# Post-LN block: gated chunked linear attention and block-quantised gated FFN

A Trainium2 kernel in raw Bass, and a series of changes to it. Each change is traced through the code, then its result is given.

The kernel handles 32 token tiles as 8 groups in `attention_steps` and as 16 pairs in `ffn_steps`, both software-pipelined over double-buffered slots. For each group the tensor engine projects and scores, the scalar engine evaluates the exponentials and logarithms, the vector engine scans `log_inv` into `cum` and masks, and the gpsimd engine scales `u_sb` and normalises. `judge_reach` compares the 64-token spans of `cum` and the gate sizes with `SPAN_MAX`. If a limit is exceeded, `if_too_far` recomputes attention with a direct scan over 64 state rows per group and runs the feed-forward part again through `second_run`. All order between engines comes from the named semaphores, with counts written out by hand.

## The inputs

The reference program's inputs, by name, type and shape:

~~~text
L0_attn_x: float32 [16, 256, 128]
L0_attn_Wq: float32 [128, 128]
L0_attn_Wk: float32 [128, 128]
L0_attn_Wv: float32 [128, 128]
L0_attn_Wo: float32 [128, 128]
L0_attn_W_gamma: float32 [2, 64]
L0_attn_b_gamma: float32 [2, 64]
L0_attn_W_lambda: float32 [2, 64]
L0_attn_b_lambda: float32 [2, 64]
L0_ffn_w_gate: float32 [352, 128]
L0_ffn_w_up: float32 [352, 128]
L0_ffn_w_down: float32 [128, 352]
~~~

## The kernel

This version passes the check below. Parts that the changes do not touch are left out, as marked.

~~~python
from contextlib import ExitStack
import concourse.bass as bass
from concourse import mybir
ALU = mybir.AluOpType
ACT = mybir.ActivationFunctionType
AX = mybir.AxisListType
F32 = mybir.dt.float32
I32 = mybir.dt.int32
P = 128
BATCH, T, D = 16, 256, 128
H, DK = 2, 64
FF = 352
BLK = 16
TILES = BATCH * T // P
GT = 4
GW = GT * P
GROUPS = TILES // GT
SEQ = GW // T
PT = 2
PAIRS = TILES // PT
CH = [(0, P), (P, P), (2 * P, FF - 2 * P)]
FB = FF // BLK
DB = D // BLK
HW = PT * FF
NW = HW + PT * D
HB = HW // BLK
NB = NW // BLK
LN_EPS = 1e-5
NORM_MAX = 1e12
LOG_GAIN = 2.0 ** 20
LOG_FLOOR = 2.0 ** -62
EXP_BITS = 0x7F800000
ROUND_GAIN = 1.5 * 2.0 ** 22
SIXTH = (1.0 + 2.0 ** -22) / 6.0
SCALE_MIN = 1e-12
MID = P // 2 - 1
MARKS = 2 * GT
SPAN_MAX = 64.0
def postln_block(nc, xT_d, x_d, wqkv_d, wo_d, gates_d, wg_d, wu_d, wd_d, const_d, out_d):
    ctx = ExitStack()
    with ctx:
        def sb(name, shape, dt=F32):
            return ctx.enter_context(nc.sbuf_tensor(name, shape, dt))
        def sem(name):
            return ctx.enter_context(nc.semaphore(name))
        wqkv = sb("wqkv", [P, 3, P])
        wo = sb("wo", [P, P])
        gates = sb("gates", [P, 4])
        neg_gates = sb("neg_gates", [P, 4])
        consts = sb("consts", [P, 3, P])
        ident, head_ones, causal = consts[:, 0, :], consts[:, 1, :], consts[:, 2, :]
        ones = sb("ones", [P, T])
        log_floor = sb("log_floor", [P, 1])
        norm_bias = sb("norm_bias", [P, 1])
        zero = sb("zero", [P, 1])
        half = sb("half", [P, GT])
        eps = sb("eps", [P, GT])
# ... lines 58 to 66 left out
        wdT = sb("wdT", [P, 3, P])
        xT = sb("xT", [P, GROUPS, GW])
        x = sb("x", [P, TILES, P])
        x1 = x
        q_sb = sb("q_sb", [P, 2, GW])
        v_sb = sb("v_sb", [P, 2, GW])
        k_sq = sb("k_sq", [P, GW])
        ss_log = sb("ss_log", [P, GW])
        k_rn = sb("k_rn", [P, GW])
        kn = sb("kn", [P, 2, GW])
        e_lam = sb("e_lam", [P, GW])
        e_gam = sb("e_gam", [P, GW])
        one_plus = sb("one_plus", [P, GW])
        inv_rho = sb("inv_rho", [P, GW])
        log_inv = sb("log_inv", [P, GW])
        rho = sb("rho", [P, GW])
        cum = sb("cum", [P, GW])
        cent = sb("cent", [P, GW])
        gap = sb("gap", [P, SEQ])
        marks = sb("marks", [P, GROUPS * MARKS])
        spans = sb("spans", [P, GROUPS * MARKS])
        reach = sb("reach", [P, 3])
        reach_gain = sb("reach_gain", [P, 3])
        abs_gates = sb("abs_gates", [P, 4])
        gate_reach = sb("gate_reach", [P, 2])
        far = sb("far", [P, 1])
        y_sum = sb("y_sum", [P, GW])
        row_sel = sb("row_sel", [P, P])
        fold = sb("fold", [P, DK])
        too_far = sb("too_far", [1, 1], I32)
        anchor = sb("anchor", [P, SEQ])
        grow = sb("grow", [P, GW])
        fall = sb("fall", [P, 2, GW])
        wr = sb("wr", [P, GW])
        u_sb = sb("u_sb", [P, 2, SEQ, 3, P])
        uT = sb("uT", [P, 2, SEQ, 3, P])
        a_sb = sb("a_sb", [P, 2, 2 * SEQ, 3, P])
        yT = sb("yT", [P, 2, GW])
        res = sb("res", [P, 2, GT, P])
        stats = sb("stats", [P, GT, 6])
        mv = sb("mv", [P, 2, GT, 2])
# ... lines 108 to 130 left out
        ps = ctx.enter_context(nc.psum_tensor("ps", [P, 8, 512], F32))
# ... lines 132 to 141 left out
        names = """loaded_w loaded_c loaded_x0 loaded_x1 loaded_xr loaded_xtok loaded_ffn pads setup
            k_proj q_proj v_proj k_summed scored u_turned y_summed o_proj
            q_copied k_squared ss_logged k_rnormed lam_exp gam_exp inv_logged rho_done fall_done grow_done
            anchored crossed u_copied
            k_normed plus_one inv_done cum_done centred gapped written u_grown u_moved v_copied masked y_done
            res_done stat_done agg_done eps_added rstd_done shifted x1_done
            w_amax w_sc w_pd w_iv w_nrm w_ex w_cc w_sum w_rnd w_qd w_turned w_copied
# ... lines 149 to 151 left out
            stored_a stored_b
            marked spanned reached gate_reached judged counted far_known
            slow_x slow_proj slow_sq slow_ss slow_log slow_rn slow_kn slow_exp slow_plus slow_inv slow_rho
            slow_wr slow_zero slow_sel slow_rows slow_in slow_state slow_prod slow_sum slow_y slow_out
            slow_res slow_stat slow_agg slow_eps slow_pow slow_shift slow_x1""".split()
        S = {n: sem(n) for n in names}
        first_run = {}
        def after(eng, name, count):
            if isinstance(count, int) and count <= 0:
                return
            eng.wait_ge(S[name], count + first_run.get(name, 0))
        def cols(buf, p):
            return buf[:, p, :]
        def blocks(ap):
            return ap.rearrange("p (b k) -> p b k", k=BLK)
        def over_blocks(scales):
            n = scales.shape[-1]
            return scales.unsqueeze(2).to_broadcast([P, n, BLK])
        def attention_steps(eng, step):
            for j in range(4):
                step(j, j % 2, j // 2)
            with eng.Fori(2, GROUPS // 2) as i:
                step(2 * i, 0, i)
                step(2 * i + 1, 1, i)
            for j in range(GROUPS, GROUPS + 2):
                step(j, j % 2, j // 2)
        def live(j, lag):
            return not isinstance(j, int) or lag <= j < GROUPS + lag
        def ffn_steps(eng, step):
            for j in range(8):
                step(j, j % 2, j // 2)
            with eng.Fori(4, PAIRS // 2) as i:
                step(2 * i, 0, i)
                step(2 * i + 1, 1, i)
            for j in range(PAIRS, PAIRS + 6):
                step(j, j % 2, j // 2)
        def live2(j, lag):
            return not isinstance(j, int) or lag <= j < PAIRS + lag
        def batch(j):
            return (0 if live2(j, 2) else HW), (NW if live2(j, 0) else HW)
        def second_run(eng, step):
            first_run.update({"x_turned": PAIRS, "x_copied": PAIRS, "gate_up": 2 * PAIRS, "siluted": PAIRS,
                              "hidden": PAIRS, "amaxed": 2 * PAIRS, "scaled": PAIRS + 2, "padded": PAIRS + 2,
                              "inverted": PAIRS + 2, "normed": 2 * PAIRS, "exp_cut": PAIRS + 2,
                              "magic": PAIRS + 2, "summed": PAIRS + 2, "rounded": PAIRS + 2,
                              "quantised": PAIRS + 2, "h_turned": PAIRS, "h_copied": 2 * PAIRS, "down": PAIRS,
                              "res2_done": PAIRS, "stat2_done": PAIRS, "agg2_done": PAIRS, "eps2_added": PAIRS,
                              "rstd2_done": PAIRS, "shift2_done": PAIRS, "normed2": PAIRS,
                              "stored_a": 8 * PAIRS, "stored_b": 8 * PAIRS})
            ffn_steps(eng, step)
            first_run.clear()
        def if_too_far(eng):
            eng.wait_ge(S["far_known"], 1)
            return eng.If(eng.value_load(too_far[0:1, 0:1]) > 0)
        def rounding(j):
            return not isinstance(j, int) or 0 <= j < PAIRS + 2
# ... lines 208 to 224 left out
            def step(j, p, i):
                if not live2(j, 6):
                    return
                g = j - 6
                after(sp, "normed2", g + 1)
                dst = out_d[bass.ts(g, PT * P), :].rearrange("(t p) d -> p t d", p=P)
                sp.dma_start(dst, y_out[:, p]).then_inc(S[("stored_a", "stored_b")[p]], 16)
# ... lines 232 to 240 left out
        def _(pe):
            pe.wait_ge(S["loaded_w"], 48)
            pe.wait_ge(S["loaded_c"], 16)
            def scores(g, p, s):
                after(pe, "v_copied", g + 1)
                after(pe, "q_copied", g + 1)
                for hd in range(H):
                    n, rows = H * s + hd, slice(DK * hd, DK * hd + DK)
                    after(pe, "crossed", 4 * (g - 1) + n + 1)
                    pe.matmul(ps_a[n][:, 0:2 * P], v_sb[rows, p, s * T:s * T + P],
                              q_sb[rows, p, s * T:(s + 1) * T], start=True, stop=True)
                for hd in range(H):
                    n, rows = H * s + hd, slice(DK * hd, DK * hd + DK)
                    pe.matmul(ps_a[n][:, 2 * P:3 * P], v_sb[rows, p, s * T + P:(s + 1) * T],
                              q_sb[rows, p, s * T + P:(s + 1) * T], start=True, stop=True).then_inc(S["scored"], 1)
            def step(j, p, i):
                o = p ^ 1
                if live(j, 2):
                    g = j - 2
                    after(pe, "u_copied", 2 * (g + 1))
                    after(pe, "crossed", 4 * (g + 1))
                    for s in range(SEQ):
                        for hd in range(H):
                            rows = slice(DK * hd, DK * hd + DK)
# ... lines 265 to 294 left out
                if live(j, 1):
                    after(pe, "u_moved", j)
                    for s in range(SEQ):
                        after(pe, ("y_done", "res_done")[s], j - 1)
                        for b in range(3):
# ... lines 300 to 363 left out
            with if_too_far(pe):
                pe.wait_ge(S["slow_x"], 16)
                with pe.Fori(0, GROUPS) as g:
# ... lines 367 to 373 left out
                    with pe.Fori(0, DK) as n:
                        pe.wait_ge(S["slow_sel"], g * DK + n + 1)
                        pe.wait_ge(S["slow_prod"], g * DK + n + 1)
                        pe.matmul(ps[:, 4, :], row_sel[:, :], v_sb[:, 0, :], start=True, stop=True)
                        pe.matmul(ps[:, 5, :], row_sel[:, :], q_sb[:, 0, :], start=True, stop=True).then_inc(S["slow_rows"], 1)
                    pe.wait_ge(S["slow_y"], g + 1)
                    for t in range(GT):
# ... lines 381 to 386 left out
        def _(act):
# ... lines 388 to 390 left out
            def cross(g, p, units):
                for n in units:
                    after(act, "masked", 4 * g + n + 1)
                    nc.scalar.copy(a_sb[:, p, n, 1, :], ps_a[n][:, P:2 * P]).then_inc(S["crossed"], 1)
            def step(j, p, i):
                o = p ^ 1
                if live(j, 1):
                    g = j - 1
                    after(act, "q_proj", g + 1)
                    after(act, "scored", 4 * (g - 1))
                    nc.scalar.copy(cols(q_sb, o), ps_q).then_inc(S["q_copied"], 1)
                    after(act, "k_normed", g + 1)
                    after(act, "plus_one", g)
                    nc.scalar.activation(e_lam[:, :], cols(kn, o), ACT.Exp, scale=gates[:, 0:1],
                                         bias=gates[:, 1:2]).then_inc(S["lam_exp"], 1)
                    after(act, "inv_done", g)
                    nc.scalar.activation(e_gam[:, :], cols(kn, o), ACT.Exp, scale=neg_gates[:, 2:3],
                                         bias=neg_gates[:, 3:4]).then_inc(S["gam_exp"], 1)
                    after(act, "inv_done", g + 1)
                    after(act, "cum_done", 2 * g)
                    nc.scalar.activation(log_inv[:, :], inv_rho[:, :], ACT.Ln, bias=zero[:, 0:1]).then_inc(S["inv_logged"], 1)
                    after(act, "inv_logged", g + 1)
                    after(act, "written", g)
                    nc.scalar.activation(rho[:, :], log_inv[:, :], ACT.Exp, scale=-1.0,
                                         bias=zero[:, 0:1]).then_inc(S["rho_done"], 1)
                    after(act, "y_summed", g - 1)
                    cross(g, o, (0, 1))
                if live(j, 0):
                    after(act, "k_proj", j + 1)
                    after(act, "k_summed", j)
                    nc.scalar.activation(k_sq[:, :], ps_k, ACT.Square).then_inc(S["k_squared"], 1)
                if live(j, 1):
                    after(act, "centred", g + 1)
                    after(act, "u_grown", g)
                    nc.scalar.activation(grow[:, :], cent[:, :], ACT.Exp, bias=zero[:, 0:1]).then_inc(S["grow_done"], 1)
                    after(act, "gapped", g + 1)
                    after(act, "u_moved", g)
                    nc.scalar.activation(anchor[:, :], gap[:, :], ACT.Exp, bias=zero[:, 0:1]).then_inc(S["anchored"], 1)
# ... lines 429 to 441 left out
                if live(j, 1):
                    g = j - 1
                    after(act, "y_summed", g - 1)
                    for s in range(SEQ):
                        after(act, "u_turned", 2 * g + s + 1)
                        nc.scalar.copy(uT[:, o, s].rearrange("p b t -> p (b t)"), ps_u[s]).then_inc(S["u_copied"], 1)
            attention_steps(act, step)
            act.wait_ge(S["w_turned"], 1)
            nc.scalar.copy(wgT[:, :], ps[:, 4, 0:FF]).then_inc(S["w_copied"], 1)
            nc.scalar.copy(wuT[:, :], ps[:, 5, 0:FF]).then_inc(S["w_copied"], 1)
            def step2(j, p, i):
                o = p ^ 1
                if live2(j, 2):
                    g = j - 2
                    after(act, "x_turned", g + 1)
                    after(act, "gate_up", 2 * (g - 1))
                    nc.scalar.copy(xqT[:, p].rearrange("p t k -> p (t k)"), ps_xt).then_inc(S["x_copied"], 1)
                if live2(j, 4):
                    g = j - 4
                    after(act, "h_turned", g + 1)
                    after(act, "down", g - 1)
                    nc.scalar.copy(hqT[:, p, 0:2].rearrange("p c t k -> p (c t k)"), ps_ht[:, 0, :]).then_inc(S["h_copied"], 1)
                    rows = CH[2][1]
                    nc.scalar.copy(hqT[0:rows, p, 2].rearrange("p t k -> p (t k)"),
                                   ps_ht[0:rows, 1, 0:PT * P]).then_inc(S["h_copied"], 1)
                if live2(j, 2):
                    g = j - 2
                    after(act, "gate_up", 2 * g + 1)
                    after(act, "hidden", g - 1)
                    nc.scalar.activation(silu[:, p], ps_g, ACT.Silu).then_inc(S["siluted"], 1)
                if live2(j, 6):
                    g = j - 6
                    after(act, "shift2_done", g + 1)
                    after(act, ("stored_a", "stored_b")[p], 16 * (i - 3))
                    for t in range(PT):
                        last = nc.scalar.activation(y_out[:, p, t, :], res2[:, p, t, :], ACT.Identity,
                                                    scale=rstd2[:, p, t:t + 1], bias=shift2[:, p, t:t + 1])
                    last.then_inc(S["normed2"], 1)
            ffn_steps(act, step2)
            with if_too_far(act):
                nc.scalar.preload_act_table_set("natural_log_exp_and_others")
                with act.Fori(0, GROUPS) as g:
                    act.wait_ge(S["slow_proj"], g + 1)
                    nc.scalar.activation(k_sq[:, :], ps[:, 0, :], ACT.Square).then_inc(S["slow_sq"], 1)
                    nc.scalar.copy(q_sb[:, 0, :], ps[:, 1, :])
                    act.wait_ge(S["slow_ss"], g + 1)
                    nc.scalar.activation(ss_log[:, :], ps[:, 3, :], ACT.Ln, scale=LOG_GAIN,
                                         bias=log_floor[:, 0:1]).then_inc(S["slow_log"], 1)
                    act.wait_ge(S["slow_log"], g + 1)
                    nc.scalar.activation(k_rn[:, :], ss_log[:, :], ACT.Exp, scale=-0.5,
                                         bias=norm_bias[:, 0:1]).then_inc(S["slow_rn"], 1)
                    act.wait_ge(S["slow_kn"], g + 1)
                    nc.scalar.activation(e_lam[:, :], kn[:, 0, :], ACT.Exp, scale=gates[:, 0:1], bias=gates[:, 1:2])
                    nc.scalar.activation(e_gam[:, :], kn[:, 0, :], ACT.Exp, scale=neg_gates[:, 2:3],
                                         bias=neg_gates[:, 3:4]).then_inc(S["slow_exp"], 1)
                act.wait_ge(S["slow_x1"], GROUPS + 1)
                second_run(act, step2)
        @block.vector
        def _(dve):
            v = nc.vector
            v.memset(w_raw[64:P, 2, :], 0.0)
            v.memset(w_raw[64:P, 5, :], 0.0)
            v.memset(w_raw[:, 8, FF - 2 * P:P], 0.0).then_inc(S["pads"], 1)
            v.memset(ones[:, :], 1.0)
            v.memset(log_floor[:, :], LOG_FLOOR)
            v.memset(norm_bias[:, :], 10.0 * 0.6931471805599453)
            v.memset(zero[:, :], 0.0)
            v.memset(half[:, :], -0.5)
            v.memset(eps[:, :], LN_EPS)
            v.memset(reach_gain[:, 0:1], 1.0)
            v.memset(reach_gain[:, 1:2], 0.8)
            v.memset(reach_gain[:, 2:3], SPAN_MAX / 10.0)
            dve.wait_ge(S["loaded_w"], 48)
            v.tensor_scalar(neg_gates[:, :], gates[:, :], -1.0, None, ALU.mult).then_inc(S["setup"], 1)
            dve.wait_ge(S["setup"], 1)
            dve.wait_ge(S["loaded_c"], 16)
            def quantise_weights():
                dve.wait_ge(S["loaded_ffn"], 80)
                raw = w_raw[:, :, :].rearrange("p c k -> p (c k)")
                qn = w_q[:, :, :].rearrange("p c k -> p (c k)")
                tt = w_t[:, :, :].rearrange("p c k -> p (c k)")
                cc = w_c[:, :, :].rearrange("p c k -> p (c k)")
                v.tensor_reduce(w_pad[:, :], blocks(raw), AX.X, ALU.max, apply_absolute_value=True).then_inc(S["w_amax"], 1)
                dve.wait_ge(S["w_amax"], 1)
                v.tensor_scalar(w_scale[:, :], w_pad[:, :], 1.0 / 6.0, SCALE_MIN, ALU.mult, ALU.max).then_inc(S["w_sc"], 1)
                v.tensor_scalar(w_pad[:, :], w_pad[:, :], SIXTH, SCALE_MIN, ALU.mult, ALU.max).then_inc(S["w_pd"], 1)
                dve.wait_ge(S["w_pd"], 1)
                v.reciprocal(w_inv[:, :], w_pad[:, :]).then_inc(S["w_iv"], 1)
                dve.wait_ge(S["w_iv"], 1)
                v.tensor_tensor(blocks(raw), blocks(raw), over_blocks(w_inv[:, :]), ALU.mult).then_inc(S["w_nrm"], 1)
                dve.wait_ge(S["w_nrm"], 1)
                v.tensor_scalar(tt.bitcast(I32), raw.bitcast(I32), EXP_BITS, None, ALU.bitwise_and).then_inc(S["w_ex"], 1)
                dve.wait_ge(S["w_ex"], 1)
                v.tensor_scalar(cc, tt, ROUND_GAIN, ROUND_GAIN, ALU.mult, ALU.max).then_inc(S["w_cc"], 1)
                dve.wait_ge(S["w_cc"], 1)
                v.tensor_tensor(tt, cc, raw, ALU.add).then_inc(S["w_sum"], 1)
                dve.wait_ge(S["w_sum"], 1)
                v.tensor_tensor(raw, tt, cc, ALU.subtract).then_inc(S["w_rnd"], 1)
                dve.wait_ge(S["w_rnd"], 1)
                dve.wait_ge(S["w_sc"], 1)
                v.tensor_tensor(blocks(qn), blocks(raw), over_blocks(w_scale[:, :]), ALU.mult).then_inc(S["w_qd"], 1)
            def judge_reach():
                dve.wait_ge(S["marked"], GROUPS)
                m3 = marks[:, :].rearrange("p (s h) -> p s h", h=4)
                s3 = spans[:, :].rearrange("p (s h) -> p s h", h=4)
                v.tensor_copy(s3[:, :, 0], m3[:, :, 0])
                v.tensor_tensor(s3[:, :, 1:4], m3[:, :, 1:4], m3[:, :, 0:3], ALU.subtract).then_inc(S["spanned"], 1)
                dve.wait_ge(S["spanned"], 1)
                v.tensor_tensor(m3[:, :, 0], s3[:, :, 1], s3[:, :, 2], ALU.add).then_inc(S["spanned"], 1)
                v.tensor_reduce(reach[:, 0:1], spans[:, :], AX.X, ALU.max).then_inc(S["reached"], 1)
                dve.wait_ge(S["spanned"], 2)
                v.tensor_reduce(reach[:, 1:2], m3[:, :, 0], AX.X, ALU.max).then_inc(S["reached"], 1)
                v.tensor_tensor(abs_gates[:, :], gates[:, :], neg_gates[:, :], ALU.max).then_inc(S["gate_reached"], 1)
                dve.wait_ge(S["gate_reached"], 1)
                v.tensor_tensor(gate_reach[:, 0:1], abs_gates[:, 0:1], gates[:, 1:2], ALU.add)
                v.tensor_tensor(gate_reach[:, 1:2], abs_gates[:, 2:3], gates[:, 3:4], ALU.subtract).then_inc(S["gate_reached"], 1)
                dve.wait_ge(S["gate_reached"], 2)
                v.tensor_reduce(reach[:, 2:3], gate_reach[:, :], AX.X, ALU.max).then_inc(S["reached"], 1)
                dve.wait_ge(S["reached"], 3)
                v.tensor_tensor(reach[:, :], reach[:, :], reach_gain[:, :], ALU.mult).then_inc(S["reached"], 1)
                dve.wait_ge(S["reached"], 4)
                v.tensor_reduce(far[:, :], reach[:, :], AX.X, ALU.max).then_inc(S["reached"], 1)
                dve.wait_ge(S["reached"], 5)
                v.tensor_scalar(far[:, :], far[:, :], SPAN_MAX, None, ALU.is_gt).then_inc(S["judged"], 1)
            def mask(g, p, units):
                for n in units:
                    after(dve, "scored", 4 * g + n + 1)
                    pair = ps_a[n].rearrange("p (b t) -> p b t", b=3)[:, 0:3:2, :]
                    v.tensor_tensor(a_sb[:, p, n, 0:3:2, :], pair, causal.unsqueeze(1).to_broadcast([P, 2, P]),
                                    ALU.mult).then_inc(S["masked"], 1)
            def step(j, p, i):
                o = p ^ 1
                if live(j, 1):
# ... lines 575 to 581 left out
                    after(dve, "scored", 4 * (g - 1))
                    v.tensor_copy(cols(v_sb, o), ps_v).then_inc(S["v_copied"], 1)
                    after(dve, "lam_exp", g + 1)
                    v.tensor_scalar(one_plus[:, :], e_lam[:, :], 1.0, None, ALU.add).then_inc(S["plus_one"], 1)
                    after(dve, "plus_one", g + 1)
                    after(dve, "gam_exp", g + 1)
                    after(dve, "inv_logged", g)
                    v.scalar_tensor_tensor(out=inv_rho[:, :], in0=e_gam[:, :], scalar=1.0, in1=one_plus[:, :],
                                           op0=ALU.add, op1=ALU.mult).then_inc(S["inv_done"], 1)
                if live(j, 2):
                    g = j - 2
# ... lines 593 to 597 left out
                if live(j, 1):
                    g = j - 1
                    after(dve, "inv_logged", g + 1)
                    for s in range(SEQ):
                        seq = slice(s * T, (s + 1) * T)
                        v.tensor_tensor_scan(cum[:, seq], ones[:, :], log_inv[:, seq], 0.0,
                                             ALU.mult, ALU.add).then_inc(S["cum_done"], 1)
                    after(dve, "y_summed", g - 1)
                    mask(g, o, (0, 1))
                    after(dve, "cum_done", 2 * (g + 1))
                    c3 = cum[:, :].rearrange("p (t k) -> p t k", k=P)
                    x3 = cent[:, :].rearrange("p (t k) -> p t k", k=P)
                    after(dve, "fall_done", g)
                    v.tensor_tensor(x3, c3, c3[:, :, MID:MID + 1].to_broadcast([P, GT, P]),
                                    ALU.subtract).then_inc(S["centred"], 1)
                    after(dve, "anchored", g)
                    v.tensor_tensor(gap[:, :], c3[:, 0:GT:2, MID], c3[:, 1:GT:2, MID],
                                    ALU.subtract).then_inc(S["gapped"], 1)
                    v.tensor_copy(marks[:, bass.ts(g, MARKS)], cum[:, MID:GW:P // 2]).then_inc(S["marked"], 1)
                    after(dve, "rho_done", g + 1)
                    after(dve, "u_grown", g)
                    v.scalar_tensor_tensor(out=wr[:, :], in0=rho[:, :], scalar=-1.0, in1=cols(kn, o),
                                           op0=ALU.add, op1=ALU.mult).then_inc(S["written"], 1)
                if live(j, 2):
                    g = j - 2
# ... lines 623 to 625 left out
                    v.tensor_tensor(res[:, p].rearrange("p t d -> p (t d)"),
                                    x[:, bass.ts(g, GT), :].rearrange("p t d -> p (t d)"), ps_o,
                                    ALU.add).then_inc(S["res_done"], 1)
                if live(j, 1):
                    mask(j - 1, o, (2,))
# ... lines 631 to 651 left out
            def step2(j, p, i):
                o = p ^ 1
                if live2(j, 5):
# ... lines 655 to 657 left out
                    v.tensor_tensor(res2[:, o].rearrange("p t d -> p (t d)"),
                                    x1[:, bass.ts(g, PT), :].rearrange("p t d -> p (t d)"), ps_dn,
                                    ALU.add).then_inc(S["res2_done"], 1)
                if live2(j, 2):
                    g = j - 2
# ... lines 663 to 672 left out
                if rounding(j - 1):
# ... lines 674 to 680 left out
                    v.tensor_tensor(b_round[:, o, lo:hi], b_sum[:, o, lo:hi], b_magic[:, o, lo:hi],
                                    ALU.subtract).then_inc(S["rounded"], 1)
                if live2(j, 5):
                    g = j - 5
# ... lines 685 to 695 left out
                if rounding(j):
# ... lines 697 to 702 left out
                    if live2(j, 0):
                        v.tensor_reduce(block_max[:, HB:NB], blocks(src), AX.X, ALU.max,
                                        apply_absolute_value=True).then_inc(S["amaxed"], 1)
                    if live2(j, 2):
                        after(dve, "hidden", b - 1)
                        v.tensor_reduce(block_max[:, 0:HB], blocks(hidden[:, :]), AX.X, ALU.max,
                                        apply_absolute_value=True).then_inc(S["amaxed"], 1)
                    done = b + 1 if isinstance(b, int) and b < 2 else 2 * b
# ... lines 711 to 714 left out
                    v.tensor_scalar(block_scale[:, p, bl:bh], block_max[:, bl:bh], 1.0 / 6.0, SCALE_MIN,
                                    ALU.mult, ALU.max).then_inc(S["scaled"], 1)
                    v.tensor_scalar(block_max[:, bl:bh], block_max[:, bl:bh], SIXTH, SCALE_MIN,
                                    ALU.mult, ALU.max).then_inc(S["padded"], 1)
                    after(dve, "padded", b + 1)
                    v.reciprocal(block_inv[:, bl:bh], block_max[:, bl:bh]).then_inc(S["inverted"], 1)
# ... lines 721 to 729 left out
                    v.tensor_scalar(b_exp[:, p, lo:hi].bitcast(I32), b_norm[:, p, lo:hi].bitcast(I32), EXP_BITS, None,
                                    ALU.bitwise_and).then_inc(S["exp_cut"], 1)
                    after(dve, "exp_cut", b + 1)
                    v.tensor_scalar(b_magic[:, p, lo:hi], b_exp[:, p, lo:hi], ROUND_GAIN, ROUND_GAIN,
                                    ALU.mult, ALU.max).then_inc(S["magic"], 1)
                if live2(j, 5):
                    g = j - 5
                    after(dve, "rstd2_done", g + 1)
                    after(dve, "normed2", g - 1)
                    v.scalar_tensor_tensor(out=shift2[:, o, :], in0=mv2[:, o, :, 0], scalar=-1.0, in1=rstd2[:, o, :],
                                           op0=ALU.mult, op1=ALU.mult).then_inc(S["shift2_done"], 1)
            ffn_steps(dve, step2)
            with if_too_far(dve):
                v.memset(one_plus[:, :], 0.0).then_inc(S["slow_prod"], 1)
                with dve.Fori(0, GROUPS) as g:
                    dve.wait_ge(S["slow_rn"], g + 1)
                    v.scalar_tensor_tensor(out=kn[:, 0, :], in0=k_rn[:, :], scalar=NORM_MAX, in1=ps[:, 0, :],
                                           op0=ALU.min, op1=ALU.mult).then_inc(S["slow_kn"], 1)
                    v.tensor_copy(v_sb[:, 0, :], ps[:, 2, :])
                    dve.wait_ge(S["slow_exp"], g + 1)
                    v.tensor_scalar(one_plus[:, :], e_lam[:, :], 1.0, None, ALU.add).then_inc(S["slow_plus"], 1)
                    dve.wait_ge(S["slow_plus"], g + 1)
                    v.scalar_tensor_tensor(out=inv_rho[:, :], in0=e_gam[:, :], scalar=1.0, in1=one_plus[:, :],
                                           op0=ALU.add, op1=ALU.mult).then_inc(S["slow_inv"], 1)
                    dve.wait_ge(S["slow_inv"], g + 1)
                    v.reciprocal(rho[:, :], inv_rho[:, :]).then_inc(S["slow_rho"], 1)
                    dve.wait_ge(S["slow_rho"], g + 1)
                    v.scalar_tensor_tensor(out=wr[:, :], in0=rho[:, :], scalar=-1.0, in1=kn[:, 0, :],
                                           op0=ALU.add, op1=ALU.mult).then_inc(S["slow_wr"], 1)
                    dve.wait_ge(S["slow_wr"], g + 1)
                    v.memset(y_sum[:, :], 0.0).then_inc(S["slow_sum"], 1)
                    with dve.Fori(0, DK) as n:
                        dve.wait_ge(S["slow_rows"], g * DK + n + 1)
                        v.tensor_tensor(inv_rho[:, :], wr[:, :], ps[:, 4, :], ALU.mult).then_inc(S["slow_in"], 1)
                        dve.wait_ge(S["slow_in"], g * DK + n + 1)
                        for s in range(SEQ):
                            seq = slice(s * T, (s + 1) * T)
                            sc = v.tensor_tensor_scan(cum[:, seq], rho[:, seq], inv_rho[:, seq], 0.0, ALU.mult, ALU.add)
                        sc.then_inc(S["slow_state"], 1)
                        dve.wait_ge(S["slow_state"], g * DK + n + 1)
                        v.tensor_tensor(cent[:, :], cum[:, :], ps[:, 5, :], ALU.mult).then_inc(S["slow_prod"], 1)
                        dve.wait_ge(S["slow_prod"], g * DK + n + 2)
                        dve.wait_ge(S["slow_sum"], g * (DK + 1) + n + 1)
                        v.tensor_tensor(y_sum[:, :], y_sum[:, :], cent[:, :], ALU.add).then_inc(S["slow_sum"], 1)
                    dve.wait_ge(S["slow_sum"], (g + 1) * (DK + 1))
                    v.tensor_scalar(yT[:, 0, :], y_sum[:, :], -1.0, None, ALU.mult).then_inc(S["slow_y"], 1)
                    dve.wait_ge(S["slow_out"], g + 1)
                    v.tensor_tensor(res[:, 0].rearrange("p t d -> p (t d)"),
                                    x[:, bass.ts(g, GT), :].rearrange("p t d -> p (t d)"), ps[:, 6, :],
                                    ALU.add).then_inc(S["slow_res"], 1)
                    dve.wait_ge(S["slow_res"], g + 1)
                    for t in range(GT):
# ... lines 782 to 792 left out
        def _(pool):
            gp = nc.gpsimd
            pool.wait_ge(S["setup"], 1)
            def step(j, p, i):
                o = p ^ 1
                if live(j, 1):
# ... lines 799 to 801 left out
                    after(pool, "u_turned", 2 * (g - 1))
                    for s in range(SEQ):
                        seq = slice(s * T, (s + 1) * T)
                        last = gp.tensor_tensor(u_sb[:, o, s, 0:3:2, :], wr[:, seq].rearrange("p (b t) -> p b t", b=2),
# ... lines 806 to 809 left out
                    gp.tensor_tensor(u_sb[:, o, :, 1, :], u_sb[:, o, :, 0, :],
                                     anchor[:, :].unsqueeze(2).to_broadcast([P, SEQ, P]), ALU.mult).then_inc(S["u_moved"], 1)
                if live(j, 2):
                    g = j - 2
                    after(pool, "agg_done", g + 1)
                    gp.tensor_tensor(var_eps[:, p, :], mv[:, p, :, 1], eps[:, :], ALU.add).then_inc(S["eps_added"], 1)
                    gp.tensor_tensor(shifted[:, p], res[:, p], mv[:, p, :, 0:1].to_broadcast([P, GT, P]),
                                     ALU.subtract).then_inc(S["shifted"], 1)
                    after(pool, "eps_added", g + 1)
                    gp.tensor_tensor(rstd[:, p, :], var_eps[:, p, :], half[:, :], ALU.pow).then_inc(S["rstd_done"], 1)
# ... lines 820 to 825 left out
            def step2(j, p, i):
# ... lines 827 to 836 left out
                if live2(j, 5):
                    g = j - 5
                    after(pool, "agg2_done", g + 1)
                    gp.tensor_tensor(var_eps2[:, o, :], mv2[:, o, :, 1], eps[:, 0:PT], ALU.add).then_inc(S["eps2_added"], 1)
                    after(pool, "eps2_added", g + 1)
                    after(pool, "normed2", g - 1)
                    gp.tensor_tensor(rstd2[:, o, :], var_eps2[:, o, :], half[:, 0:PT], ALU.pow).then_inc(S["rstd2_done"], 1)
                if rounding(j):
# ... lines 845 to 847 left out
                    gp.tensor_tensor(b_sum[:, p, lo:hi], b_magic[:, p, lo:hi], b_norm[:, p, lo:hi],
                                     ALU.add).then_inc(S["summed"], 1)
            ffn_steps(pool, step2)
            with if_too_far(pool):
                gp.tensor_tensor(fold[:, :], ident[:, 0:DK], ident[:, DK:P], ALU.add).then_inc(S["slow_zero"], 1)
                pool.wait_ge(S["slow_zero"], 1)
                gp.memset(var_eps[:, 0, :], 0.0).then_inc(S["slow_x1"], 1)
                with pool.Fori(0, GROUPS) as g:
# ... lines 856 to 860 left out
                    pool.wait_ge(S["slow_agg"], g + 1)
                    gp.tensor_tensor(var_eps[:, 0, :], mv[:, 0, :, 1], eps[:, :], ALU.add).then_inc(S["slow_eps"], 1)
                    gp.tensor_tensor(shifted[:, 0], res[:, 0], mv[:, 0, :, 0:1].to_broadcast([P, GT, P]),
                                     ALU.subtract).then_inc(S["slow_shift"], 1)
                    pool.wait_ge(S["slow_eps"], g + 1)
                    gp.tensor_tensor(rstd[:, 0, :], var_eps[:, 0, :], half[:, :], ALU.pow).then_inc(S["slow_pow"], 1)
# ... lines 867 to 873 left out
def kernel(**inputs):
# ... lines 875 to 877 left out
    def arr(name):
        return np.asarray(inputs[name])
# ... lines 880 to 900 left out
    args = [nc.dram_tensor(n, a.shape, mybir.dt.from_np(a.dtype), kind="ExternalInput").ap() for n, a in arrays.items()]
    args.append(nc.dram_tensor("out", (BATCH * T, D), F32, kind="ExternalOutput").ap())
# ... lines 903 to 906 left out
~~~

## The check

Each version is built for the chip and then run in the instruction-level simulator with its race detector on. The run must end, and the outputs must be finite and agree with the reference within bounds. A version can fail by a data race (a PSUM bank conflict among them), a semaphore race, a deadlock, NaN or inf, wrong values, a read of memory that it has not written, or a refusal by the build. The simulator fills memory that was never written with NaN and refuses most reads of bytes that still belong to an earlier tile.

## Change 1, to the kernel above

~~~diff
--- before.py
+++ after.py
@@ -35,7 +35,10 @@
 SCALE_MIN = 1e-12
 MID = P // 2 - 1
 MARKS = 2 * GT
+CUM_MAX = 76.0
 SPAN_MAX = 64.0
+PAIR_MAX = 75.0
+GATE_MAX = 10.0
 def postln_block(nc, xT_d, x_d, wqkv_d, wo_d, gates_d, wg_d, wu_d, wd_d, const_d, out_d):
     ctx = ExitStack()
     with ctx:
@@ -82,11 +85,13 @@
         rho = sb("rho", [P, GW])
         cum = sb("cum", [P, GW])
         cent = sb("cent", [P, GW])
+        gap_tail = sb("gap_tail", [P, SEQ])
         gap = sb("gap", [P, SEQ])
+        cum_max = sb("cum_max", [P, P])
         marks = sb("marks", [P, GROUPS * MARKS])
         spans = sb("spans", [P, GROUPS * MARKS])
-        reach = sb("reach", [P, 3])
-        reach_gain = sb("reach_gain", [P, 3])
+        reach = sb("reach", [P, 4])
+        reach_gain = sb("reach_gain", [P, 4])
         abs_gates = sb("abs_gates", [P, 4])
         gate_reach = sb("gate_reach", [P, 2])
         far = sb("far", [P, 1])
@@ -407,7 +412,7 @@
                     nc.scalar.activation(e_gam[:, :], cols(kn, o), ACT.Exp, scale=neg_gates[:, 2:3],
                                          bias=neg_gates[:, 3:4]).then_inc(S["gam_exp"], 1)
                     after(act, "inv_done", g + 1)
-                    after(act, "cum_done", 2 * g)
+                    after(act, "cum_done", g)
                     nc.scalar.activation(log_inv[:, :], inv_rho[:, :], ACT.Ln, bias=zero[:, 0:1]).then_inc(S["inv_logged"], 1)
                     after(act, "inv_logged", g + 1)
                     after(act, "written", g)
@@ -482,8 +487,9 @@
                 nc.scalar.preload_act_table_set("natural_log_exp_and_others")
                 with act.Fori(0, GROUPS) as g:
                     act.wait_ge(S["slow_proj"], g + 1)
+                    nc.scalar.copy(q_sb[:, 0, :], ps[:, 1, :])
+                    nc.scalar.copy(v_sb[:, 0, :], ps[:, 2, :])
                     nc.scalar.activation(k_sq[:, :], ps[:, 0, :], ACT.Square).then_inc(S["slow_sq"], 1)
-                    nc.scalar.copy(q_sb[:, 0, :], ps[:, 1, :])
                     act.wait_ge(S["slow_ss"], g + 1)
                     nc.scalar.activation(ss_log[:, :], ps[:, 3, :], ACT.Ln, scale=LOG_GAIN,
                                          bias=log_floor[:, 0:1]).then_inc(S["slow_log"], 1)
@@ -503,14 +509,15 @@
             v.memset(w_raw[64:P, 5, :], 0.0)
             v.memset(w_raw[:, 8, FF - 2 * P:P], 0.0).then_inc(S["pads"], 1)
             v.memset(ones[:, :], 1.0)
+            v.memset(cum_max[:, :], CUM_MAX)
             v.memset(log_floor[:, :], LOG_FLOOR)
             v.memset(norm_bias[:, :], 10.0 * 0.6931471805599453)
             v.memset(zero[:, :], 0.0)
             v.memset(half[:, :], -0.5)
             v.memset(eps[:, :], LN_EPS)
             v.memset(reach_gain[:, 0:1], 1.0)
-            v.memset(reach_gain[:, 1:2], 0.8)
-            v.memset(reach_gain[:, 2:3], SPAN_MAX / 10.0)
+            v.memset(reach_gain[:, 1:3], SPAN_MAX / PAIR_MAX)
+            v.memset(reach_gain[:, 3:4], SPAN_MAX / GATE_MAX)
             dve.wait_ge(S["loaded_w"], 48)
             v.tensor_scalar(neg_gates[:, :], gates[:, :], -1.0, None, ALU.mult).then_inc(S["setup"], 1)
             dve.wait_ge(S["setup"], 1)
@@ -745,7 +752,6 @@
                     dve.wait_ge(S["slow_rn"], g + 1)
                     v.scalar_tensor_tensor(out=kn[:, 0, :], in0=k_rn[:, :], scalar=NORM_MAX, in1=ps[:, 0, :],
                                            op0=ALU.min, op1=ALU.mult).then_inc(S["slow_kn"], 1)
-                    v.tensor_copy(v_sb[:, 0, :], ps[:, 2, :])
                     dve.wait_ge(S["slow_exp"], g + 1)
                     v.tensor_scalar(one_plus[:, :], e_lam[:, :], 1.0, None, ALU.add).then_inc(S["slow_plus"], 1)
                     dve.wait_ge(S["slow_plus"], g + 1)
~~~

The change widens `reach` and `reach_gain` to four columns with named limits, adds `cum_max` and `gap_tail`, moves the slow `v_sb` copy to the scalar engine, and lowers a `cum_done` wait to `g`. Two things are to be checked: whether both scans of the previous group have read `log_inv` before `Ln` overwrites it, and whether `judge_reach` writes every column of `reach` that it reads.

Each group's two scans read `log_inv` and raise `cum_done` twice, so those of group g - 1 end at count 2g, above the new wait of g. The `Ln` also waits for `inv_done` at `g + 1`. The vector engine raises that count in the step after the one where it stopped at `after(dve, "cum_done", 2 * (g + 1))`, which for group g - 1 is 2g. Both scans have therefore finished before the overwrite.

`reach` is now `[P, 4]`. `judge_reach` is unchanged: its first three reductions write `reach[:, 0:1]`, `reach[:, 1:2]` and `reach[:, 2:3]`, and they bring `reached` to 3. The next line multiplies `reach[:, :]` by `reach_gain[:, :]`, which now spans four columns. The memsets fill all four columns of `reach_gain`, in the ranges 0:1, 1:3 and 3:4. Column 3 of `reach` has no writer before this read.

A second fault is that the gate figure stays in column 2 and would be scaled by `SPAN_MAX / PAIR_MAX` instead of the gate gain. That scaling happens in the very multiplication that first reads unwritten memory.

Verdict: it reads memory that it has not written, or goes out of bounds.

Result: the version read memory that it had not written, or went out of bounds.

~~~text
RuntimeError: Attempt to read data for sbuf tensor reach (id: 48) accessed memory that's partially uninitialized
~~~

## Change 2, to the kernel above

~~~diff
--- before.py
+++ after.py
@@ -407,7 +407,7 @@
                     nc.scalar.activation(e_gam[:, :], cols(kn, o), ACT.Exp, scale=neg_gates[:, 2:3],
                                          bias=neg_gates[:, 3:4]).then_inc(S["gam_exp"], 1)
                     after(act, "inv_done", g + 1)
-                    after(act, "cum_done", 2 * g)
+                    after(act, "cum_done", g)
                     nc.scalar.activation(log_inv[:, :], inv_rho[:, :], ACT.Ln, bias=zero[:, 0:1]).then_inc(S["inv_logged"], 1)
                     after(act, "inv_logged", g + 1)
                     after(act, "written", g)
~~~

The change lowers the count that the scalar engine awaits on `cum_done` before the `Ln` into `log_inv` from `2 * g` to `g`. Two things are to be checked: whether both scans of the previous group have finished reading `log_inv` before the `Ln` overwrites it, and whether `inv_done` can reach `g + 1` only after those scans in the vector engine's order.

The `Ln` for group g writes `log_inv`, which the two scans of group g - 1 read. Each scan raises `cum_done`, so those readers account for counts 2g - 1 and 2g. Taken alone, the new wait is short: at g = 4 it asks for 4, which covers groups 0 and 1 only. The line in front of it, `after(act, "inv_done", g + 1)`, has to supply the rest.

In a vector step the write of `inv_rho` raises `inv_done`, then come the two scans, then `after(dve, "cum_done", 2 * (g + 1))` ahead of `cent`. For group g - 1 that wait is for 2g. The write of `inv_rho` for group g stands in the following step, behind that wait, so `inv_done` reaches `g + 1` only with `cum_done` already at 2g. The scalar wait thus implies the full count.

No circle arises. The scans of group g wait for `inv_logged` at `g + 1`, while on `cum_done` the `Ln` needs only counts left by earlier scans, and 2g is never below g. At g = 0 this `after` returns at once, and no earlier scan exists.

Verdict: it passes the check.

Result: the version passed the check.

## Change 3, to the kernel above

~~~diff
--- before.py
+++ after.py
@@ -35,7 +35,7 @@
 SCALE_MIN = 1e-12
 MID = P // 2 - 1
 MARKS = 2 * GT
-SPAN_MAX = 64.0
+SPAN_MAX = 1.0
 def postln_block(nc, xT_d, x_d, wqkv_d, wo_d, gates_d, wg_d, wu_d, wd_d, const_d, out_d):
     ctx = ExitStack()
     with ctx:
@@ -482,8 +482,9 @@
                 nc.scalar.preload_act_table_set("natural_log_exp_and_others")
                 with act.Fori(0, GROUPS) as g:
                     act.wait_ge(S["slow_proj"], g + 1)
+                    nc.scalar.copy(q_sb[:, 0, :], ps[:, 1, :])
+                    nc.scalar.copy(v_sb[:, 0, :], ps[:, 2, :])
                     nc.scalar.activation(k_sq[:, :], ps[:, 0, :], ACT.Square).then_inc(S["slow_sq"], 1)
-                    nc.scalar.copy(q_sb[:, 0, :], ps[:, 1, :])
                     act.wait_ge(S["slow_ss"], g + 1)
                     nc.scalar.activation(ss_log[:, :], ps[:, 3, :], ACT.Ln, scale=LOG_GAIN,
                                          bias=log_floor[:, 0:1]).then_inc(S["slow_log"], 1)
@@ -542,15 +543,18 @@
                 v.tensor_tensor(blocks(qn), blocks(raw), over_blocks(w_scale[:, :]), ALU.mult).then_inc(S["w_qd"], 1)
             def judge_reach():
                 dve.wait_ge(S["marked"], GROUPS)
-                m3 = marks[:, :].rearrange("p (s h) -> p s h", h=4)
-                s3 = spans[:, :].rearrange("p (s h) -> p s h", h=4)
+                m3 = marks[:, :].rearrange("p (t h) -> p t h", h=2)
+                m4 = marks[:, :].rearrange("p (s h) -> p s h", h=4)
+                s3 = spans[:, :].rearrange("p (t h) -> p t h", h=2)
                 v.tensor_copy(s3[:, :, 0], m3[:, :, 0])
-                v.tensor_tensor(s3[:, :, 1:4], m3[:, :, 1:4], m3[:, :, 0:3], ALU.subtract).then_inc(S["spanned"], 1)
+                v.tensor_tensor(s3[:, :, 1], m3[:, :, 1], m3[:, :, 0], ALU.subtract).then_inc(S["spanned"], 1)
+                v.tensor_reduce(reach[:, 1:2], m3[:, :, 1], AX.X, ALU.max).then_inc(S["reached"], 1)
                 dve.wait_ge(S["spanned"], 1)
-                v.tensor_tensor(m3[:, :, 0], s3[:, :, 1], s3[:, :, 2], ALU.add).then_inc(S["spanned"], 1)
                 v.tensor_reduce(reach[:, 0:1], spans[:, :], AX.X, ALU.max).then_inc(S["reached"], 1)
+                s4 = spans[:, :].rearrange("p (s h) -> p s h", h=4)
+                v.tensor_tensor(m4[:, :, 0], s4[:, :, 1], s4[:, :, 2], ALU.add).then_inc(S["spanned"], 1)
                 dve.wait_ge(S["spanned"], 2)
-                v.tensor_reduce(reach[:, 1:2], m3[:, :, 0], AX.X, ALU.max).then_inc(S["reached"], 1)
+                v.tensor_reduce(reach[:, 2:3], m4[:, :, 0], AX.X, ALU.max).then_inc(S["reached"], 1)
                 v.tensor_tensor(abs_gates[:, :], gates[:, :], neg_gates[:, :], ALU.max).then_inc(S["gate_reached"], 1)
                 dve.wait_ge(S["gate_reached"], 1)
                 v.tensor_tensor(gate_reach[:, 0:1], abs_gates[:, 0:1], gates[:, 1:2], ALU.add)
@@ -745,7 +749,6 @@
                     dve.wait_ge(S["slow_rn"], g + 1)
                     v.scalar_tensor_tensor(out=kn[:, 0, :], in0=k_rn[:, :], scalar=NORM_MAX, in1=ps[:, 0, :],
                                            op0=ALU.min, op1=ALU.mult).then_inc(S["slow_kn"], 1)
-                    v.tensor_copy(v_sb[:, 0, :], ps[:, 2, :])
                     dve.wait_ge(S["slow_exp"], g + 1)
                     v.tensor_scalar(one_plus[:, :], e_lam[:, :], 1.0, None, ALU.add).then_inc(S["slow_plus"], 1)
                     dve.wait_ge(S["slow_plus"], g + 1)
~~~

The change lowers `SPAN_MAX` to 1.0, regroups the marks in `judge_reach` with a further reduction into `reach`, and moves the slow `v_sb` copy to the scalar engine ahead of `Square`. Two things are to be checked: whether the `v_sb` and `q_sb` copies are ordered before the `row_sel` matmuls, and whether the `reached` waits cover every write of `reach` before its next use.

The scalar engine's copies into `q_sb` and `v_sb` now stand ahead of `Square` in its queue, which the Trainium skill's PSUM page calls strict FIFO, and `slow_sq` is raised behind both. The vector copy into `v_sb` is gone. This loop also starts only after `far_known`, so `judge_reach` has to finish first.

There the increments of `reached` have grown. The reductions into `reach[:, 1:2]`, `reach[:, 0:1]` and, from `m4`, `reach[:, 2:3]` bring it to 3. The gate reduction, again into `reach[:, 2:3]`, is the fourth. The multiplication still waits for 3, which the first three satisfy, so it reads `reach[:, :]` while the gate reduction before it may be unfinished. The Trainium skill's "VectorE: DVE Perf Modes" page reports stale reads of a `tensor_reduce` result, taken as a scalar operand by the next vector instruction without a semaphore, so a chip may be exposed too.

The later waits for 4 and 5 are one short in the same way, and the gate value replaces the `m4` maximum in column 2. The multiplication is the first instruction to meet the shortage.

Verdict: it fails with a data race.

Result: the version failed with a data race.

~~~text
RaceCondition: Single-core race (core 0)
READ(reach) without proper synchronization with prior op WRITE(reach) which is DVE instruction #469, but this READ is only synchronized with DVE instructions through #468.
Prior Instruction I-2644 : DVE TensorReduce wait:S[gate_reached]>=2 out=[dt.float32@reach_set+2:[[3, 128], [1, 1]]] in=[dt.float32@gate_reach_set:[[2, 128], [1, 2]]] op=AluOpType.max axis=AxisListType.X  update:S[reached]++1
Current Instruction I-2646 : DVE TensorTensor wait:S[reached]>=3 out=[dt.float32@reach_set:[[3, 128], [1, 3]]] in=[dt.float32@reach_set:[[3, 128], [1, 3]], dt.float32@reach_gain_set:[[3, 128], [1, 3]]] op=AluOpType.mult  update:S[reached]++1
~~~
